# A change to a kernel

A Trainium2 kernel in raw Bass. Each change is traced through the code before it is run; then its result is given, and at the end why.

## The inputs

From the reference program:

~~~python
kernel_name = 'mk_seq_postln_d1_jaxref_r8_f10af3'
~~~

The reference program's inputs, by name, type and shape:

~~~text
L0_attn_x: float32 [4, 512, 128]
L0_attn_W_qkv: float32 [384, 128]
L0_attn_W_out: float32 [128, 128]
L0_ffn_gate_w: float32 [64, 128]
L0_ffn_gate_bias: float32 [64]
L0_ffn_Wg: float32 [64, 88, 128]
L0_ffn_Wu: float32 [64, 88, 128]
L0_ffn_Wd: float32 [64, 128, 88]
L0_ffn_Sg: float32 [176, 128]
L0_ffn_Su: float32 [176, 128]
L0_ffn_Sd: float32 [128, 176]
~~~

## The kernel

This version passes the check below. Parts that the changes do not touch are left out, as marked.

~~~python
from contextlib import ExitStack
import concourse.bass as bass
from concourse import mybir
TOK, E = 2048, 128
BATCH, SEQ = 4, 512
HEADS, HD = 16, 8
P = 128
NT = TOK // P
TPB = SEQ // P
NE, INTER = 64, 88
SHARED = 2 * INTER
GROUPS, TOPK, TOPG = 8, 8, 4
GE = NE // GROUPS
RSCALE = 2.5
SC = -(-SHARED // P)
RPC = P // NE
RC = INTER // RPC
NCH = SC + RC
SLOTS = 4
ROUNDS = RC // SLOTS
QB = TOK // 512
HA = HD + 1
HP = HA * HD
THIRDS = ((0, 6), (6, 5), (11, 5))
CW = 3 * P
NONE = -3.0e38
C_CAUSAL = 0
C_BMASK = C_CAUSAL + P
C_IDENT = C_BMASK + HEADS * HA
C_END = C_IDENT + P
def build(nc, x_tok, x_t, w_qkv, w_out, gate_w, gate_bias, w_chunks, consts, out):
    f32 = mybir.dt.float32
    f32r = mybir.dt.float32r
    ALU = mybir.AluOpType
    ACT = mybir.ActivationFunctionType
    AX = mybir.AxisListType
    ds = bass.ds
    ctx = ExitStack()
    with ctx:
        def sb(name, shape, dt=f32):
            return ctx.enter_context(nc.sbuf_tensor(name, shape, dt))
        def sem(name):
            return ctx.enter_context(nc.semaphore(name))
# ... lines 44 to 52 left out
        ident = cst[:, C_IDENT:C_IDENT + P]
# ... lines 54 to 81 left out
        sc = sb("sc", [P, TPB, NE])
# ... lines 83 to 90 left out
        gtop = sb("gtop", [P, TPB, GROUPS])
        gtake = sb("gtake", [P, TPB, GROUPS])
        gleft = sb("gleft", [P, TPB, GROUPS])
        gm = sb("gm", [P, TPB * GROUPS])
        sg4 = sb("sg4", [P, TPB * GROUPS, GE])
        top = sb("top", [P, TPB, TOPK])
        left = sb("left", [P, TPB, NE])
        wt = sb("wt", [P, TPB, NE])
        wsum = sb("wsum", [P, 3, TPB])
        rwd = sb("rwd", [P, TPB, NE, RPC])
        rt = sb("rt", [P, TOK])
        raw = sb("raw", [P, SLOTS, CW])
        wh = sb("wh", [P, SLOTS, CW], f32r)
        wl = sb("wl", [P, SLOTS, CW], f32r)
        ug = sb("ug", [P, 4, 512])
        hh = sb("hh", [P, 4, 512])
        hhi = sb("hhi", [P, 4, 512], f32r)
        hlo = sb("hlo", [P, 4, 512], f32r)
        osb = sb("osb", [P, QB, 512])
        bns2 = sb("bns2", [P, NT, 6])
        mv2 = sb("mv2", [P, NT, 2])
        vare2 = sb("vare2", [P, NT])
        std2 = sb("std2", [P, NT])
        rstd2 = sb("rstd2", [P, NT])
        shift2 = sb("shift2", [P, NT])
        yo = xtok
        bank = [ctx.enter_context(nc.psum_tensor(f"bank{i}", [P, 512], f32)) for i in range(8)]
# ... lines 118 to 120 left out
        bbk = bank[7]
# ... lines 122 to 135 left out
        s_vev = sem("s_vev")
# ... lines 137 to 165 left out
        s_lg = sem("s_lg")
        s_sig = sem("s_sig")
        s_sfc = sem("s_sfc")
        s_grp = sem("s_grp")
        s_rch = sem("s_rch")
        s_settled = sem("s_settled")
        s_rw = sem("s_rw")
        s_rtt = sem("s_rtt")
        s_idr = sem("s_idr")
        s_rte = sem("s_rte")
# ... lines 176 to 188 left out
        s_bn2 = sem("s_bn2")
        s_mv2 = sem("s_mv2")
        s_va2 = sem("s_va2")
        s_sd2 = sem("s_sd2")
        s_rs2 = sem("s_rs2")
        s_sh2 = sem("s_sh2")
        s_yo = sem("s_yo")
        s_out = sem("s_out")
        FIRST, SECOND, INNER, LAST = range(4)
        block = ctx.enter_context(nc.Block())
        @block.sync
        def _(sp):
            def load_x(t, b, c):
                sp.dma_start(xt[:, c, :], x_t[:, ds(t * P, P)]).then_inc(s_xt[c], 16)
            for c in range(3):
                load_x(c, 0, c)
            sp.dma_start(cst[:, :], consts).then_inc(s_cst, 16)
            load_x(3, 0, 3)
            sp.dma_start(wo[:, :], w_out).then_inc(s_small, 16)
            sp.dma_start(gw[:, :], gate_w).then_inc(s_small, 16)
            sp.dma_start(bias[:, :], gate_bias).then_inc(s_small, 16)
            sp.dma_start(xtok[:, :, :], x_tok).then_inc(s_xtok, 16)
            for ci in range(SLOTS):
                sp.dma_start(raw[:, ci, :], w_chunks[ci]).then_inc(s_raw[ci], 16)
            with sp.Fori(1, BATCH) as b:
                for c in range(4):
                    sp.wait_ge(s_proj, 4 * b + c - 3)
                    load_x(4 * b + c, b, c)
            def load_chunk(ci, k):
                sp.wait_ge(s_wh, ci - SLOTS + 1)
                sp.wait_ge(s_wl, ci - SLOTS + 1)
                sp.dma_start(raw[:, k, :], w_chunks[ds(ci, 1)].rearrange("a p n -> p (a n)"))\
                  .then_inc(s_raw[k], 16)
            with sp.Fori(1, NCH // SLOTS) as i:
                for k in range(SLOTS):
                    load_chunk(SLOTS * i + k, k)
            for k in range(NCH % SLOTS):
                load_chunk(NCH - NCH % SLOTS + k, k)
            for n in range(QB):
                sp.wait_ge(s_yo, 4 * (n + 1))
                sp.dma_start(out[:, 4 * n:4 * n + 4, :], yo[:, 4 * n:4 * n + 4, :]).then_inc(s_out, 16)
            sp.wait_ge(s_out, 16 * QB)
        @block.gpsimd
        def _(pool):
# ... lines 233 to 235 left out
            def outer(t, c, k):
                pool.wait_ge(s_fea, t + 1)
                pool.wait_ge(s_vev, t + 1)
                nc.gpsimd.tensor_tensor(
                    pr[:, k], fea[:, c, E:2 * E].rearrange("p (h d) -> p h d", h=HEADS).unsqueeze(2)
                    .to_broadcast([P, HEADS, HA, HD]),
                    vaug[:, c].unsqueeze(3).to_broadcast([P, HEADS, HA, HD]), ALU.mult).then_inc(s_pr, 1)
            def pairs(t, k):
                pool.wait_ge(s_qs, 3 * t + 3)
                v = qs[:, k].rearrange("p h a d -> p (h a) d")
                nc.gpsimd.tensor_tensor(hs[:, k], v[:, :, 0:HD // 2], v[:, :, HD // 2:HD], ALU.add)\
                    .then_inc(s_hs, 1)
            def finish(b):
                pool.wait_ge(s_x1te, b + 1)
                pool.wait_ge(s_x1h, b + 1)
                nc.gpsimd.tensor_tensor(x1tl[:, ds(512 * b, 512)], x1ts[:, :],
                                        x1th[:, ds(512 * b, 512)].bitcast(f32), ALU.subtract)\
                    .then_inc(s_x1l, 1)
            def biased(b):
                pool.wait_ge(s_sig, b + 1)
                nc.gpsimd.tensor_tensor(sfc[:, :, :].rearrange("p (t g) e -> p t (g e)", t=TPB), sc[:, :, :],
                                        bias[:, :].unsqueeze(1).to_broadcast([P, TPB, NE]), ALU.add)\
                    .then_inc(s_sfc, 1)
            def slot(b, c, kind):
                t = 4 * b + c
                if not (kind == LAST and c >= 2):
                    outer(t + 2, (c + 2) % 4, c % 2)
                if not (kind == LAST and c == 3):
                    pairs(t + 1, (c + 1) % 2)
                if c == 2 and kind != FIRST:
                    finish(b - 1)
                    biased(b - 1)
            outer(0, 0, 0)
            outer(1, 1, 1)
            pairs(0, 0)
            pool.wait_ge(s_small, 48)
            for c in range(4):
                slot(0, c, FIRST)
            slot(1, 0, SECOND)
            with pool.Fori(1, BATCH - 1) as b:
                for c in (1, 2, 3):
                    slot(b, c, INNER)
                slot(b + 1, 0, INNER)
            for c in (1, 2, 3):
                slot(BATCH - 1, c, LAST)
            def split_weights(ci, k):
                pool.wait_ge(s_wh, ci + 1)
                nc.gpsimd.tensor_tensor(wl[:, k, :], raw[:, k, :], wh[:, k, :].bitcast(f32),
                                        ALU.subtract).then_inc(s_wl, 1)
            def chunk(ci, j, last=False):
                for n in range(QB):
                    if n == 1 and not last:
                        split_weights(ci + 1, (j + 1) % SLOTS)
                    pool.wait_ge(s_hhi, 4 * ci + n + 1)
                    nc.gpsimd.tensor_tensor(hlo[:, n, :], hh[:, n, :], hhi[:, n, :].bitcast(f32),
                                            ALU.subtract).then_inc(s_hlo, 1)
# ... lines 292 to 302 left out
        def _(act):
            act.dma_start(wqkv[:, :], w_qkv).then_inc(s_wqkv, 16)
            act.wait_ge(s_ones, 4)
            def exps(t, c, queried=None):
                act.wait_ge(s_proj, t + 1)
                if queried is not None:
                    act.wait_ge(s_qt, queried)
                nc.scalar.activation(ex[:, c, :], pj[:, 0:2 * E], ACT.Exp).then_inc(s_ex, 1)
                nc.scalar.activation(re[:, c, :], pj[:, 0:2 * E], ACT.Relu).then_inc(s_re, 1)
                nc.scalar.activation(vaug[:, c, :, 0:HD],
                                     pj[:, 2 * E:3 * E].rearrange("p (h d) -> p h d", h=HEADS), ACT.Copy)\
                    .then_inc(s_vev, 1)
            def query(t, k):
                act.wait_ge(s_qt, t + 1)
                nc.scalar.activation(qt[:, k, :], qtb, ACT.Copy).then_inc(s_qte, 1)
            def out_transpose(t, k):
                act.wait_ge(s_aot, t + 1)
                nc.scalar.activation(aot[:, k, :], tbk[:, 0:P], ACT.Copy).then_inc(s_aote, 1)
            def deviation(b):
                act.wait_ge(s_vare, b + 1)
                nc.scalar.activation(std[:, :], vare[:, :], ACT.Sqrt).then_inc(s_std, 1)
            def normalise(b):
                act.wait_ge(s_shift, b + 1)
                for c in range(4):
                    nc.scalar.activation(x1s[:, c, :], xa[:, c, :], ACT.Identity, bias=shift[:, c:c + 1],
                                         scale=rstd[:, c:c + 1]).then_inc(s_x1, 1)
            def x1_transpose(b, src):
                act.wait_ge(s_x1t, b + 1)
                act.wait_ge(s_x1l, b + 1)
                nc.scalar.activation(x1ts[:, :], src[:, :], ACT.Copy).then_inc(s_x1te, 1)
                nc.scalar.activation(x1th[:, ds(512 * b, 512)], src[:, :], ACT.Copy).then_inc(s_x1h, 1)
            def scores(b, src):
                act.wait_ge(s_lg, b + 1)
                nc.scalar.activation(sc[:, :, :], src[:, 0:4 * NE].rearrange("p (c e) -> p c e", c=4), ACT.Sigmoid)\
                    .then_inc(s_sig, 1)
            def weights(b, src):
                act.wait_ge(s_rtt, b + 2)
                nc.scalar.activation(rt[:, ds(512 * b, 512)], src[:, :], ACT.Copy).then_inc(s_rte, 1)
            def slot(b, c, kind):
                t = 4 * b + c
                if not (kind == LAST and c >= 2):
                    exps(t + 2, (c + 2) % 4, t + 2)
                if not (kind == LAST and c == 3):
                    query(t + 1, (c + 1) % 2)
                if not (kind == FIRST and c == 0):
                    out_transpose(t - 1, (c + 1) % 2)
                if c == 1 and kind != FIRST:
                    normalise(b - 1)
                if c == 2 and kind != FIRST:
                    scores(b - 1, bbk)
                if c == 0 and kind != FIRST:
                    deviation(b - 1)
                    if kind != SECOND:
                        weights(b - 2, bbk)
                if c == 1 and kind != FIRST:
                    x1_transpose(b - 1, bbk)
            exps(0, 0)
            exps(1, 1)
            query(0, 0)
            act.wait_ge(s_cst, 16)
            nc.scalar.activation(identr[:, :], ident, ACT.Copy).then_inc(s_idr, 1)
            for c in range(4):
                slot(0, c, FIRST)
            slot(1, 0, SECOND)
            with act.Fori(1, BATCH - 1) as b:
                for c in (1, 2, 3):
                    slot(b, c, INNER)
                slot(b + 1, 0, INNER)
            for c in (1, 2, 3):
                slot(BATCH - 1, c, LAST)
            act.wait_ge(s_raw[0], 16)
            nc.scalar.activation(wh[:, 0, :], raw[:, 0, :], ACT.Copy).then_inc(s_wh, 1)
            out_transpose(NT - 1, 1)
            deviation(BATCH - 1)
            normalise(BATCH - 1)
            def split_weights(ci, k, loaded):
                act.wait_ge(s_raw[k], loaded)
                nc.scalar.activation(wh[:, k, :], raw[:, k, :], ACT.Copy).then_inc(s_wh, 1)
            def upper(u, n):
                act.wait_ge(s_h, u + 1)
                nc.scalar.activation(hhi[:, n, :], hh[:, n, :], ACT.Copy).then_inc(s_hhi, 1)
            def chunk(ci, j, i, first=False, last=False):
                for n in range(QB):
                    u = 4 * ci + n
                    act.wait_ge(s_g, u + 1)
                    nc.scalar.activation(gbk[n % 2][:, :], gbk[n % 2][:, :], ACT.Silu).then_inc(s_silu, 1)
                    if n == 0 and not last:
                        split_weights(ci + 1, (j + 1) % SLOTS, 16 * (i + (j + 1) // SLOTS + 1))
                    if not (first and n == 0):
                        upper(u - 1, (n + 3) % 4)
            x1_transpose(BATCH - 1, tbk)
            scores(BATCH - 1, tbk)
            weights(BATCH - 2, bbk)
            for ci in range(SC):
                chunk(ci, ci, 0, first=ci == 0)
            weights(BATCH - 1, ubk[0])
            with act.Fori(0, ROUNDS - 1) as i:
                for j in range(SC, SC + SLOTS):
                    chunk(SLOTS * i + j, j, i)
            for j in range(SC, SC + SLOTS):
                chunk(SLOTS * (ROUNDS - 1) + j, j, ROUNDS - 1, last=j == SC + SLOTS - 1)
            upper(4 * NCH - 1, 3)
            def sums_out(n):
                act.wait_ge(s_d, 4 * NCH - 3 + n)
                nc.scalar.activation(osb[:, n, :], ou[n][:, :], ACT.Copy).then_inc(s_osb[n], 1)
            sums_out(0)
            for n in range(QB):
                if n + 1 < QB:
                    sums_out(n + 1)
                act.wait_ge(s_va2, n + 1)
                nc.scalar.activation(std2[:, 4 * n:4 * n + 4], vare2[:, 4 * n:4 * n + 4], ACT.Sqrt)\
                    .then_inc(s_sd2, 1)
                act.wait_ge(s_sh2, n + 1)
                for t in range(4 * n, 4 * n + 4):
                    c = t % 4
                    nc.scalar.activation(yo[:, t, :], tails[n][:, P * c:P * c + P], ACT.Identity,
                                         bias=shift2[:, t:t + 1], scale=rstd2[:, t:t + 1]).then_inc(s_yo, 1)
        @block.vector
        def _(dve):
            V = nc.vector
            def elu(t, c):
                dve.wait_ge(s_re, t + 1)
                V.scalar_tensor_tensor(fea[:, c, :], ex[:, c, :], 1.0, re[:, c, :], ALU.min, ALU.add)\
                    .then_inc(s_fea, 1)
            def times_q(t, c, k, j):
                h0, m = THIRDS[j]
                dve.wait_ge(s_cum, 3 * t + j + 1)
                V.tensor_tensor(qs[:, k, h0:h0 + m],
                                cum[j][:, 0:HP * m].rearrange("p (h a d) -> p h a d", h=m, a=HA),
                                fea[:, c, HD * h0:HD * (h0 + m)].rearrange("p (h d) -> p h d", h=m)
                                .unsqueeze(2).to_broadcast([P, m, HA, HD]), ALU.mult).then_inc(s_qs, 1)
            def state(b, c):
                dve.wait_ge(s_st, 3 * b + c + 1)
                V.tensor_tensor(sm[:, c, :], sbk[:, 0:HEADS * HA], bmask, ALU.mult).then_inc(s_sm, 1)
            def total(t, k):
                dve.wait_ge(s_hs, t + 1)
                V.tensor_reduce(num[:, k].rearrange("p h a -> p (h a)"), hs[:, k], AX.X, ALU.add)\
                    .then_inc(s_num, 1)
            def with_state(t, b, c, k):
                dve.wait_ge(s_num, t + 1)
                if c:
                    dve.wait_ge(s_o, 3 * b + c)
                    V.tensor_tensor(nsum[:, k], ob[:, 0:HEADS * HA].rearrange("p (h a) -> p h a", h=HEADS),
                                    num[:, k], ALU.add).then_inc(s_nsum, 1)
            def denominator(b, c, k):
                if c:
                    dve.wait_ge(s_nsum, 3 * b + c)
                o = nsum[:, k] if c else num[:, k]
                V.tensor_scalar(den[:, k, :].unsqueeze(2), o[:, :, HD:HA], 1e-6, None, ALU.max).then_inc(s_den, 1)
            def reciprocal(t, k):
                dve.wait_ge(s_den, t + 1)
                V.reciprocal(rden[:, k, :], den[:, k, :]).then_inc(s_rden, 1)
            def divide(t, c, k):
                dve.wait_ge(s_rden, t + 1)
                o = nsum[:, k] if c else num[:, k]
                V.tensor_tensor(ao[:, k, :].rearrange("p (h d) -> p h d", h=HEADS), o[:, :, 0:HD],
                                rden[:, k, :].unsqueeze(2).to_broadcast([P, HEADS, HD]), ALU.mult)\
                    .then_inc(s_ao, 1)
            def residual(t, c):
                dve.wait_ge(s_y, t + 1)
                V.tensor_tensor(xa[:, c, :], tbk[:, P:2 * P], xtok[:, ds(t, 1), :].rearrange("p a e -> p (a e)"),
                                ALU.add).then_inc(s_xa, 1)
            def statistics(t, c):
                dve.wait_ge(s_xa, t + 1)
                V.bn_stats(bns[:, c, :], xa[:, c, :]).then_inc(s_bn, 1)
            def variance(b):
                half = E // 2
                dve.wait_ge(s_bn, 4 * b + 4)
                V.tensor_tensor(st[:, :, 0:1], bns[:, :, 1:2], bns[:, :, 4:5], ALU.add).then_inc(s_mv, 1)
                V.tensor_tensor(st[:, :, 1:2], bns[:, :, 1:2], bns[:, :, 4:5], ALU.subtract).then_inc(s_mv, 1)
                V.tensor_tensor(st[:, :, 2:3], bns[:, :, 2:3], bns[:, :, 5:6], ALU.add).then_inc(s_mv, 1)
                dve.wait_ge(s_mv, 6 * b + 3)
                V.tensor_scalar(mean[:, :].unsqueeze(2), st[:, :, 0:1], 0.5, None, ALU.mult).then_inc(s_mv, 1)
                V.tensor_tensor(st[:, :, 3:4], st[:, :, 1:2], st[:, :, 1:2], ALU.mult).then_inc(s_mv, 1)
                V.tensor_scalar(st[:, :, 4:5], st[:, :, 2:3], 0.5 / half, 1e-5, ALU.mult, ALU.add).then_inc(s_mv, 1)
                dve.wait_ge(s_mv, 6 * b + 6)
                V.scalar_tensor_tensor(vare[:, :].unsqueeze(2), st[:, :, 3:4], 0.25, st[:, :, 4:5],
                                       ALU.mult, ALU.add).then_inc(s_vare, 1)
            def scale(b):
                dve.wait_ge(s_std, b + 1)
                V.reciprocal(rstd[:, :], std[:, :]).then_inc(s_rstd, 1)
            def shifts(b):
                dve.wait_ge(s_rstd, b + 1)
                V.scalar_tensor_tensor(shift[:, :], mean[:, :], -1.0, rstd[:, :], ALU.mult, ALU.mult)\
                    .then_inc(s_shift, 1)
            STEPS = 13
            def add(ins):
                ins.then_inc(s_rch, 1)
            def settled(signal, value):
                dve.wait_ge(signal, value)
                dve.sem_inc(s_settled, 1)
            GSTEPS = 11
            def pairwise(out_, a, b_, op):
                V.tensor_tensor(out_, a, b_, op).then_inc(s_grp, 1)
            def group_1(b):
                dve.wait_ge(s_sfc, b + 1)
                pairwise(ta[:, :, :], sfc[:, :, 0:4], sfc[:, :, 4:8], ALU.max)
                pairwise(tb[:, :, :], sfc[:, :, 0:4], sfc[:, :, 4:8], ALU.min)
            def group_2(b):
                dve.wait_ge(s_grp, GSTEPS * b + 2)
                pairwise(tc[:, :, :], ta[:, :, 0:2], ta[:, :, 2:4], ALU.max)
                pairwise(td[:, :, :], ta[:, :, 0:2], ta[:, :, 2:4], ALU.min)
                pairwise(te[:, :, :], tb[:, :, 0:2], tb[:, :, 2:4], ALU.max)
            def group_3(b):
                dve.wait_ge(s_grp, GSTEPS * b + 5)
                pairwise(te[:, :, :], te[:, :, :], td[:, :, :], ALU.max)
                pairwise(ta[:, :, 0:1], tc[:, :, 0:1], tc[:, :, 1:2], ALU.max)
                pairwise(tb[:, :, 0:1], tc[:, :, 0:1], tc[:, :, 1:2], ALU.min)
            def group_4(b):
                dve.wait_ge(s_grp, GSTEPS * b + 8)
                pairwise(tf[:, :, :], te[:, :, 0:1], te[:, :, 1:2], ALU.max)
            def group_5(b):
                dve.wait_ge(s_grp, GSTEPS * b + 9)
                pairwise(tb[:, :, 0:1], tb[:, :, 0:1], tf[:, :, :], ALU.max)
            def group_6(b):
                dve.wait_ge(s_grp, GSTEPS * b + 10)
                pairwise(gs[:, :, :].rearrange("p t g -> p (t g)").unsqueeze(2), ta[:, :, 0:1], tb[:, :, 0:1], ALU.add)
            def route_1(b):
                settled(s_grp, GSTEPS * b + GSTEPS)
                for c in range(TPB):
                    last = V.max(gtop[:, c, :], gs[:, c, :])
                add(last)
            def route_2(b):
                dve.wait_ge(s_rch, STEPS * b + 1)
                add(V.tensor_copy(gtake[:, :, 0:TOPG], gtop[:, :, 0:TOPG]))
            def route_3(b):
                settled(s_rch, STEPS * b + 2)
                for c in range(TPB):
                    last = V.match_replace(gleft[:, c, :], gtake[:, c, :], gs[:, c, :], NONE)
                add(last)
            def route_4(b):
                dve.wait_ge(s_rch, STEPS * b + 3)
                add(V.tensor_scalar(gm[:, :], gleft[:, :, :].rearrange("p t g -> p (t g)"), NONE, None, ALU.is_equal))
            def route_5(b):
                dve.wait_ge(s_rch, STEPS * b + 4)
                add(V.tensor_tensor(sg4[:, :, :], sfc[:, :, :],
                                    gm[:, :].unsqueeze(2).to_broadcast([P, TPB * GROUPS, GE]), ALU.mult))
            def route_6(b):
                dve.wait_ge(s_rch, STEPS * b + 5)
                add(V.tensor_scalar(sg4[:, :, :], sg4[:, :, :], 0.0, None, ALU.add))
            sview = sg4[:, :, :].rearrange("p (t g) e -> p t (g e)", t=TPB)
            def route_7(b):
                settled(s_rch, STEPS * b + 6)
                for c in range(TPB):
                    last = V.max(top[:, c, :], sview[:, c, :])
                add(last)
            def route_8(b):
                settled(s_rch, STEPS * b + 7)
                for c in range(TPB):
                    last = V.match_replace(left[:, c, :], top[:, c, :], sview[:, c, :], NONE)
                add(last)
            def route_9(b):
                dve.wait_ge(s_rch, STEPS * b + 8)
                add(V.scalar_tensor_tensor(wt[:, :, :], left[:, :, :], NONE, sc[:, :, :], ALU.is_equal, ALU.mult))
            def route_10(b):
                dve.wait_ge(s_rch, STEPS * b + 9)
                add(V.tensor_reduce(wsum[:, 0, :], wt[:, :, :], AX.X, ALU.add))
            def route_11(b):
                dve.wait_ge(s_rch, STEPS * b + 10)
                add(V.tensor_scalar(wsum[:, 1, :], wsum[:, 0, :], 1e-20, None, ALU.add))
            def route_12(b):
                dve.wait_ge(s_rch, STEPS * b + 11)
                add(V.reciprocal(wsum[:, 2, :], wsum[:, 1, :]))
            def route_13(b):
                dve.wait_ge(s_rch, STEPS * b + 12)
                add(V.scalar_tensor_tensor(wt[:, :, :], wt[:, :, :], RSCALE,
                                           wsum[:, 2, :].unsqueeze(2).to_broadcast([P, TPB, NE]),
                                           ALU.mult, ALU.mult))
            def route_14(b):
                dve.wait_ge(s_rch, STEPS * b + 13)
                dve.wait_ge(s_rtt, b + 1)
                V.tensor_copy(rwd[:, :, :, :], wt[:, :, :].unsqueeze(3).to_broadcast([P, TPB, NE, RPC]))\
                    .then_inc(s_rw, 1)
            def slot(b, c, kind):
                t = 4 * b + c
                k, c1, k1 = c % 2, (c + 1) % 4, (c + 1) % 2
                norm = kind != FIRST
                groups = c == 3 and norm
                experts = c == 0 and kind == INNER
                running = not (kind == LAST and c == 3)
                if not (kind == LAST and c >= 2):
                    elu(t + 2, (c + 2) % 4)
                if groups:
                    group_1(b - 1)
                total(t, k)
                if groups:
                    group_2(b - 1)
                if c < 3:
                    state(b, c)
                if c == 1 and norm:
                    scale(b - 1)
                if experts:
                    route_6(b - 2)
                with_state(t, b, c, k)
                if groups:
                    group_3(b - 1)
                if c == 1 and norm:
                    shifts(b - 1)
                if running:
                    times_q(t + 1, c1, k1, 0)
                if experts:
                    route_7(b - 2)
                denominator(b, c, k)
                if groups:
                    group_4(b - 1)
                if running:
                    times_q(t + 1, c1, k1, 1)
                if experts:
                    route_8(b - 2)
                if groups:
                    group_5(b - 1)
                reciprocal(t, k)
                if running:
                    times_q(t + 1, c1, k1, 2)
                if experts:
                    route_9(b - 2)
                if groups:
                    group_6(b - 1)
                divide(t, c, k)
                if experts:
                    route_10(b - 2)
                if not (kind == FIRST and c == 0):
                    if c == 1 and norm:
                        dve.wait_ge(s_x1, 4 * b)
                    if groups:
                        route_1(b - 1)
                    residual(t - 1, (c + 3) % 4)
                    if groups:
                        route_2(b - 1)
                    if experts:
                        route_11(b - 2)
                    statistics(t - 1, (c + 3) % 4)
                if experts:
                    route_12(b - 2)
                if groups:
                    route_3(b - 1)
                if c == 0 and norm:
                    variance(b - 1)
                if groups:
                    route_4(b - 1)
                    route_5(b - 1)
                if experts:
                    route_13(b - 2)
                    route_14(b - 2)
            V.memset(gtake[:, :, TOPG:GROUPS], -NONE)
            elu(0, 0)
            elu(1, 1)
            for j in range(3):
                times_q(0, 0, 0, j)
            dve.wait_ge(s_cst, 16)
            dve.wait_ge(s_xtok, 16)
            for c in range(4):
                slot(0, c, FIRST)
            slot(1, 0, SECOND)
            with dve.Fori(1, BATCH - 1) as b:
                for c in (1, 2, 3):
                    slot(b, c, INNER)
                slot(b + 1, 0, INNER)
            for c in (1, 2, 3):
                slot(BATCH - 1, c, LAST)
            residual(NT - 1, 3)
            statistics(NT - 1, 3)
            route_6(BATCH - 2)
            variance(BATCH - 1)
            route_7(BATCH - 2)
            route_8(BATCH - 2)
            scale(BATCH - 1)
            route_9(BATCH - 2)
            shifts(BATCH - 1)
            route_10(BATCH - 2)
            route_11(BATCH - 2)
            route_12(BATCH - 2)
            route_13(BATCH - 2)
            route_14(BATCH - 2)
            def shared_unit(u):
                n = u % 4
                dve.wait_ge(s_u, u + 1)
                V.tensor_copy(ug[:, n, :], ubk[n % 2][:, :]).then_inc(s_ur, 1)
                dve.wait_ge(s_ur, u + 1)
                dve.wait_ge(s_silu, u + 1)
                V.tensor_tensor(hh[:, n, :], gbk[n % 2][:, :], ug[:, n, :], ALU.mult).then_inc(s_h, 1)
            last = BATCH - 1
            shared_unit(0)
            group_1(last)
            group_2(last)
            shared_unit(1)
            group_3(last)
            group_4(last)
            group_5(last)
            group_6(last)
            shared_unit(2)
            route_1(last)
            route_2(last)
            route_3(last)
            route_4(last)
            shared_unit(3)
# ... lines 699 to 712 left out
            def chunk(ci):
                for n in range(QB):
                    u = 4 * ci + n
                    dve.wait_ge(s_u, u + 1)
                    V.tensor_tensor(ug[:, n, :], ubk[n % 2][:, :], rt[:, 512 * n:512 * n + 512], ALU.mult)\
                        .then_inc(s_ur, 1)
                    dve.wait_ge(s_ur, u + 1)
                    dve.wait_ge(s_silu, u + 1)
                    V.tensor_tensor(hh[:, n, :], gbk[n % 2][:, :], ug[:, n, :], ALU.mult).then_inc(s_h, 1)
            dve.wait_ge(s_rte, BATCH)
            with dve.Fori(0, ROUNDS) as i:
                for j in range(SC, SC + SLOTS):
                    chunk(SLOTS * i + j)
            for n in range(QB):
# ... lines 727 to 734 left out
                dve.wait_ge(s_mv2, 4 * n + 4)
                V.tensor_scalar(vare2[:, q].unsqueeze(2), mv2[:, q, 1:2], 1e-5, None, ALU.add).then_inc(s_va2, 1)
                dve.wait_ge(s_sd2, n + 1)
                V.reciprocal(rstd2[:, q], std2[:, q]).then_inc(s_rs2, 1)
# ... lines 739 to 742 left out
        def _(pe):
            mm = nc.tensor.matmul
            def project(t, c, nth, first, t_query=None):
                pe.wait_ge(s_xt[c], 16 * nth)
                if not first:
                    pe.wait_ge(s_vev, t)
                if t_query is not None:
                    pe.wait_ge(s_qte, t_query)
                mm(pj[:, 0:3 * E], xt[:, c, :], wqkv[:, :], start=True, stop=True).then_inc(s_proj, 1)
            def query(t, c):
                pe.wait_ge(s_fea, t + 1)
                nc.tensor.transpose(qtb, fea[:, c, 0:E], ident).then_inc(s_qt, 1)
            def running(t, k, first):
                pe.wait_ge(s_pr, t + 1)
                for j, (h0, m) in enumerate(THIRDS):
                    if not first:
                        pe.wait_ge(s_qs, 3 * t + j - 2)
                    mm(cum[j][:, 0:HP * m], causal, pr[:, k, h0:h0 + m].rearrange("p h a d -> p (h a d)"),
                       start=True, stop=True).then_inc(s_cum, 1)
            def sums(b, c, first):
                t = 4 * b + c
                if c:
                    pe.wait_ge(s_qte, t + 1)
                    pe.wait_ge(s_sm, 3 * b + c)
                    if not (first and c == 1):
                        pe.wait_ge(s_nsum, 3 * b + c - 1)
                    mm(ob[:, 0:HEADS * HA], qt[:, c % 2, :], sm[:, c - 1, :], start=True, stop=True)\
                        .then_inc(s_o, 1)
                if c < 3:
                    if c == 0 and not first:
                        pe.wait_ge(s_sm, 3 * b)
                    elif c == 0:
                        pe.wait_ge(s_vev, t + 1)
                        pe.wait_ge(s_fea, t + 1)
                    mm(sbk[:, 0:HEADS * HA], fea[:, c, E:2 * E],
                       vaug[:, c].rearrange("p h a -> p (h a)"), start=(c == 0), stop=True,
                       skip_group_check=True).then_inc(s_st, 1)
            def out_transpose(t, k, first=False):
                pe.wait_ge(s_ao, t + 1)
                if not first:
                    pe.wait_ge(s_xa, t)
                nc.tensor.transpose(tbk[:, 0:P], ao[:, k, :], ident).then_inc(s_aot, 1)
            def output(t, k):
                pe.wait_ge(s_aote, t + 1)
                mm(tbk[:, P:2 * P], aot[:, k, :], wo[:, :], start=True, stop=True).then_inc(s_y, 1)
            def x1_transpose(b, dst):
                pe.wait_ge(s_x1, 4 * b + 4)
                for c in range(4):
                    last = nc.tensor.transpose(dst[:, P * c:P * c + P], x1s[:, c, :], ident)
                last.then_inc(s_x1t, 1)
            def logits(b, dst):
                pe.wait_ge(s_x1te, b + 1)
                pe.wait_ge(s_x1h, b + 1)
                for c in range(4):
                    last = mm(dst[:, NE * c:NE * c + NE], x1ts[:, P * c:P * c + P], gw[:, :], start=True, stop=True)
                last.then_inc(s_lg, 1)
            def weights(b, dst):
                pe.wait_ge(s_rw, b + 1)
                for c in range(4):
                    last = nc.tensor.transpose(dst[:, P * c:P * c + P],
                                               rwd[:, c].rearrange("p e r -> p (e r)"), ident)
                last.then_inc(s_rtt, 1)
            def slot(b, c, kind):
                t = 4 * b + c
                if not (kind == LAST and c >= 2):
                    project(t + 2, (c + 2) % 4, b + 1 + (c >= 2), False, t + 1)
                if not (kind == LAST and c == 3):
                    if kind == LAST and c == 2:
                        pe.wait_ge(s_vev, NT)
                        pe.wait_ge(s_qte, t + 1)
                    query(t + 1, (c + 1) % 4)
                if not (kind == FIRST and c == 0):
                    out_transpose(t - 1, (c + 1) % 2, kind == FIRST and c == 1)
                sums(b, c, kind == FIRST)
                if c == 2 and kind != FIRST:
                    logits(b - 1, bbk)
                if not (kind == LAST and c == 3):
                    running(t + 1, (c + 1) % 2, False)
                if not (kind == FIRST and c == 0):
                    output(t - 1, (c + 1) % 2)
                if c == 1 and kind != FIRST:
                    x1_transpose(b - 1, bbk)
                if c == 0 and kind == INNER:
                    weights(b - 2, bbk)
            pe.sem_inc(s_rtt, 1)
            pe.wait_ge(s_wqkv, 16)
            project(0, 0, 1, True)
            project(1, 1, 1, False)
            pe.wait_ge(s_cst, 16)
            pe.wait_ge(s_vev, 2)
            query(0, 0)
            running(0, 0, True)
            pe.wait_ge(s_small, 48)
            for c in range(4):
                slot(0, c, FIRST)
            slot(1, 0, SECOND)
            with pe.Fori(1, BATCH - 1) as b:
                for c in (1, 2, 3):
                    slot(b, c, INNER)
                slot(b + 1, 0, INNER)
            for c in (1, 2, 3):
                slot(BATCH - 1, c, LAST)
            def product(dst, k, col, hi, lo, start, stop):
                mm(dst, wh[:, k, col:col + P], hi, start=start, stop=False, skip_group_check=True)
                mm(dst, wh[:, k, col:col + P], lo, start=False, stop=False, skip_group_check=True)
                return mm(dst, wl[:, k, col:col + P], hi, start=False, stop=stop, skip_group_check=True)
            def down(u, k, n):
                pe.wait_ge(s_hlo, u + 1)
                product(ou[n][:, :], k, 2 * P, hhi[:, n, :], hlo[:, n, :], False, True).then_inc(s_d, 1)
            LAG = 3
            def gate_up(u, k, n):
                xs = slice(512 * n, 512 * n + 512)
                product(gbk[n % 2][:, :], k, 0, x1th[:, xs], x1tl[:, xs], True, True).then_inc(s_g, 1)
                product(ubk[n % 2][:, :], k, P, x1th[:, xs], x1tl[:, xs], True, True).then_inc(s_u, 1)
            def residual(n):
                xs = slice(512 * n, 512 * n + 512)
                if n == 0:
                    pe.wait_ge(s_idr, 1)
                    pe.wait_ge(s_vev, NT)
                elif n == 1:
                    pe.wait_ge(s_sm, 3 * BATCH)
                elif n == 2:
                    pe.wait_ge(s_nsum, 3 * BATCH)
                else:
                    pe.wait_ge(s_sig, BATCH)
                mm(ou[n][:, :], identr[:, :], x1th[:, xs], start=True, stop=False, skip_group_check=True)
                mm(ou[n][:, :], identr[:, :], x1tl[:, xs], start=False, stop=False, skip_group_check=True)
            def chunk(ci, j, n0=0):
                pe.wait_ge(s_wh, ci + 1)
                pe.wait_ge(s_wl, ci + 1)
                for n in range(n0, QB):
                    u = 4 * ci + n
                    if j == 0 and n == 3:
                        residual(3)
                    pe.wait_ge(s_h, u - 1)
                    gate_up(u, j % SLOTS, n)
                    if 4 * j + n >= LAG:
                        down(u - LAG, (4 * j + n - LAG) // 4 % SLOTS, (n - LAG) % 4)
            pe.wait_ge(s_qs, 3 * NT)
            pe.wait_ge(s_qte, NT)
            pe.wait_ge(s_wl, 1)
            gate_up(0, 0, 0)
            out_transpose(NT - 1, 1)
            residual(0)
            output(NT - 1, 1)
            residual(1)
            residual(2)
            x1_transpose(BATCH - 1, tbk)
            logits(BATCH - 1, tbk)
            weights(BATCH - 2, bbk)
            pe.wait_ge(s_rte, BATCH - 1)
            gate_up(1, 0, 1)
            pe.wait_ge(s_x1l, BATCH + 1)
            chunk(0, 0, 2)
            chunk(1, 1)
            pe.wait_ge(s_ur, 4 * SC - 1)
            weights(BATCH - 1, ubk[0])
            pe.wait_ge(s_rte, BATCH)
            with pe.Fori(0, ROUNDS) as i:
                for j in range(SC, SC + SLOTS):
                    chunk(SLOTS * i + j, j)
            def tail(n, hidden):
                pe.wait_ge(s_osb[n], 1)
                pe.wait_ge(s_h, hidden)
                for c in range(4):
                    last = nc.tensor.transpose(tails[n][:, P * c:P * c + P], osb[:, n, P * c:P * c + P], ident)
                last.then_inc(s_ot, 1)
# ... lines 910 to 921 left out
    def rows_to_columns(w, first, count, at):
        full = np.zeros((count * P, E), np.float32)
        full[:w.shape[0]] = w
        chunks[first:first + count, :, at:at + P] = full.reshape(count, P, E).transpose(0, 2, 1)
# ... lines 926 to 937 left out
    scale = float(HD) ** -0.5
# ... lines 939 to 951 left out
def kernel(**inputs):
    import concourse.bacc as _bacc
    from concourse.bass_utils import run_bass_kernel_spmd as _run
    nc = _bacc.Bacc("TRN2", target_bir_lowering=False, num_devices=1)
    arrays, args = {}, []
    for name, a in layouts(**inputs).items():
        arrays[f"in_{name}"] = a
        args.append(nc.dram_tensor(f"in_{name}", a.shape, mybir.dt.from_np(a.dtype), kind="ExternalInput").ap())
    o = nc.dram_tensor("out_x", (BATCH, SEQ, E), mybir.dt.float32, kind="ExternalOutput").ap()
    build(nc, *args, o.rearrange("b (j p) e -> p (b j) e", p=P))
    r = _run(nc, [arrays], core_ids=[0])
    return r.results[0]["out_x"]
~~~

## The check

Each version is built for the chip and then run in the instruction-level simulator with its race detector on. The run must end, and the outputs must be finite and agree with the reference within bounds. A version can fail by a data race, a semaphore race, a deadlock, NaN or inf, wrong values, a read of memory that it has not written, or a refusal by the build. The simulator fills memory that was never written with NaN and refuses most reads of bytes that still belong to an earlier tile.

## Change 1, to the kernel above

~~~diff
--- before.py
+++ after.py
@@ -97,7 +97,7 @@
         left = sb("left", [P, TPB, NE])
         wt = sb("wt", [P, TPB, NE])
         wsum = sb("wsum", [P, 3, TPB])
-        rwd = sb("rwd", [P, TPB, NE, RPC])
+        rwd = sb("rwd", [P, NT, NE, RPC])
         rt = sb("rt", [P, TOK])
         raw = sb("raw", [P, SLOTS, CW])
         wh = sb("wh", [P, SLOTS, CW], f32r)
@@ -260,11 +260,12 @@
                 t = 4 * b + c
                 if not (kind == LAST and c >= 2):
                     outer(t + 2, (c + 2) % 4, c % 2)
+                if c == 3 and kind != FIRST:
+                    biased(b - 1)
                 if not (kind == LAST and c == 3):
                     pairs(t + 1, (c + 1) % 2)
                 if c == 2 and kind != FIRST:
                     finish(b - 1)
-                    biased(b - 1)
             outer(0, 0, 0)
             outer(1, 1, 1)
             pairs(0, 0)
@@ -336,12 +337,12 @@
                 nc.scalar.activation(sc[:, :, :], src[:, 0:4 * NE].rearrange("p (c e) -> p c e", c=4), ACT.Sigmoid)\
                     .then_inc(s_sig, 1)
             def weights(b, src):
-                act.wait_ge(s_rtt, b + 2)
+                act.wait_ge(s_rtt, b + 1)
                 nc.scalar.activation(rt[:, ds(512 * b, 512)], src[:, :], ACT.Copy).then_inc(s_rte, 1)
             def slot(b, c, kind):
                 t = 4 * b + c
-                if not (kind == LAST and c >= 2):
-                    exps(t + 2, (c + 2) % 4, t + 2)
+                if not (kind == LAST):
+                    exps(t + 3, (c + 3) % 4, t + 2)
                 if not (kind == LAST and c == 3):
                     query(t + 1, (c + 1) % 2)
                 if not (kind == FIRST and c == 0):
@@ -349,15 +350,14 @@
                 if c == 1 and kind != FIRST:
                     normalise(b - 1)
                 if c == 2 and kind != FIRST:
+                    x1_transpose(b - 1, bbk)
+                if c == 3 and kind != FIRST:
                     scores(b - 1, bbk)
                 if c == 0 and kind != FIRST:
                     deviation(b - 1)
-                    if kind != SECOND:
-                        weights(b - 2, bbk)
-                if c == 1 and kind != FIRST:
-                    x1_transpose(b - 1, bbk)
             exps(0, 0)
             exps(1, 1)
+            exps(2, 2)
             query(0, 0)
             act.wait_ge(s_cst, 16)
             nc.scalar.activation(identr[:, :], ident, ACT.Copy).then_inc(s_idr, 1)
@@ -372,7 +372,9 @@
                 slot(BATCH - 1, c, LAST)
             act.wait_ge(s_raw[0], 16)
             nc.scalar.activation(wh[:, 0, :], raw[:, 0, :], ACT.Copy).then_inc(s_wh, 1)
+            weights(0, bbk)
             out_transpose(NT - 1, 1)
+            weights(1, bbk)
             deviation(BATCH - 1)
             normalise(BATCH - 1)
             def split_weights(ci, k, loaded):
@@ -570,8 +572,7 @@
                                            ALU.mult, ALU.mult))
             def route_14(b):
                 dve.wait_ge(s_rch, STEPS * b + 13)
-                dve.wait_ge(s_rtt, b + 1)
-                V.tensor_copy(rwd[:, :, :, :], wt[:, :, :].unsqueeze(3).to_broadcast([P, TPB, NE, RPC]))\
+                V.tensor_copy(rwd[:, ds(TPB * b, TPB), :, :], wt[:, :, :].unsqueeze(3).to_broadcast([P, TPB, NE, RPC]))\
                     .then_inc(s_rw, 1)
             def slot(b, c, kind):
                 t = 4 * b + c
@@ -582,68 +583,63 @@
                 running = not (kind == LAST and c == 3)
                 if not (kind == LAST and c >= 2):
                     elu(t + 2, (c + 2) % 4)
-                if groups:
-                    group_1(b - 1)
                 total(t, k)
-                if groups:
-                    group_2(b - 1)
                 if c < 3:
                     state(b, c)
                 if c == 1 and norm:
                     scale(b - 1)
                 if experts:
-                    route_6(b - 2)
+                    route_3(b - 2)
                 with_state(t, b, c, k)
-                if groups:
-                    group_3(b - 1)
                 if c == 1 and norm:
                     shifts(b - 1)
+                if experts:
+                    route_4(b - 2)
                 if running:
                     times_q(t + 1, c1, k1, 0)
                 if experts:
-                    route_7(b - 2)
+                    route_5(b - 2)
                 denominator(b, c, k)
-                if groups:
-                    group_4(b - 1)
                 if running:
                     times_q(t + 1, c1, k1, 1)
                 if experts:
-                    route_8(b - 2)
+                    route_6(b - 2)
                 if groups:
-                    group_5(b - 1)
+                    group_1(b - 1)
                 reciprocal(t, k)
                 if running:
                     times_q(t + 1, c1, k1, 2)
                 if experts:
-                    route_9(b - 2)
+                    route_7(b - 2)
                 if groups:
-                    group_6(b - 1)
+                    group_2(b - 1)
                 divide(t, c, k)
                 if experts:
-                    route_10(b - 2)
+                    route_8(b - 2)
+                if groups:
+                    group_3(b - 1)
                 if not (kind == FIRST and c == 0):
                     if c == 1 and norm:
                         dve.wait_ge(s_x1, 4 * b)
+                    residual(t - 1, (c + 3) % 4)
+                    if experts:
+                        route_9(b - 2)
                     if groups:
-                        route_1(b - 1)
-                    residual(t - 1, (c + 3) % 4)
-                    if groups:
-                        route_2(b - 1)
-                    if experts:
-                        route_11(b - 2)
+                        group_4(b - 1)
+                        group_5(b - 1)
                     statistics(t - 1, (c + 3) % 4)
-                if experts:
-                    route_12(b - 2)
-                if groups:
-                    route_3(b - 1)
                 if c == 0 and norm:
                     variance(b - 1)
-                if groups:
-                    route_4(b - 1)
-                    route_5(b - 1)
                 if experts:
+                    route_10(b - 2)
+                    route_11(b - 2)
+                    route_12(b - 2)
                     route_13(b - 2)
                     route_14(b - 2)
+                if groups:
+                    group_6(b - 1)
+                    route_1(b - 1)
+                    route_2(b - 1)
             V.memset(gtake[:, :, TOPG:GROUPS], -NONE)
             elu(0, 0)
             elu(1, 1)
@@ -660,20 +656,24 @@
                 slot(b + 1, 0, INNER)
             for c in (1, 2, 3):
                 slot(BATCH - 1, c, LAST)
+            before, last = BATCH - 2, BATCH - 1
             residual(NT - 1, 3)
+            route_3(before)
             statistics(NT - 1, 3)
-            route_6(BATCH - 2)
-            variance(BATCH - 1)
-            route_7(BATCH - 2)
-            route_8(BATCH - 2)
-            scale(BATCH - 1)
-            route_9(BATCH - 2)
-            shifts(BATCH - 1)
-            route_10(BATCH - 2)
-            route_11(BATCH - 2)
-            route_12(BATCH - 2)
-            route_13(BATCH - 2)
-            route_14(BATCH - 2)
+            route_4(before)
+            variance(last)
+            route_5(before)
+            route_6(before)
+            route_7(before)
+            scale(last)
+            route_8(before)
+            shifts(last)
+            route_9(before)
+            route_10(before)
+            route_11(before)
+            route_12(before)
+            route_13(before)
+            route_14(before)
             def shared_unit(u):
                 n = u % 4
                 dve.wait_ge(s_u, u + 1)
@@ -681,7 +681,6 @@
                 dve.wait_ge(s_ur, u + 1)
                 dve.wait_ge(s_silu, u + 1)
                 V.tensor_tensor(hh[:, n, :], gbk[n % 2][:, :], ug[:, n, :], ALU.mult).then_inc(s_h, 1)
-            last = BATCH - 1
             shared_unit(0)
             group_1(last)
             group_2(last)
@@ -800,36 +799,34 @@
                 pe.wait_ge(s_rw, b + 1)
                 for c in range(4):
                     last = nc.tensor.transpose(dst[:, P * c:P * c + P],
-                                               rwd[:, c].rearrange("p e r -> p (e r)"), ident)
+                                               rwd[:, TPB * b + c].rearrange("p e r -> p (e r)"), ident)
                 last.then_inc(s_rtt, 1)
             def slot(b, c, kind):
                 t = 4 * b + c
-                if not (kind == LAST and c >= 2):
-                    project(t + 2, (c + 2) % 4, b + 1 + (c >= 2), False, t + 1)
+                if kind != LAST:
+                    project(t + 3, (c + 3) % 4, b + 1 + (c >= 1), False, t + 1)
                 if not (kind == LAST and c == 3):
-                    if kind == LAST and c == 2:
+                    if kind == LAST:
                         pe.wait_ge(s_vev, NT)
                         pe.wait_ge(s_qte, t + 1)
                     query(t + 1, (c + 1) % 4)
                 if not (kind == FIRST and c == 0):
                     out_transpose(t - 1, (c + 1) % 2, kind == FIRST and c == 1)
+                if c == 2 and kind != FIRST:
+                    x1_transpose(b - 1, bbk)
                 sums(b, c, kind == FIRST)
+                if not (kind == LAST and c == 3):
+                    running(t + 1, (c + 1) % 2, False)
                 if c == 2 and kind != FIRST:
                     logits(b - 1, bbk)
-                if not (kind == LAST and c == 3):
-                    running(t + 1, (c + 1) % 2, False)
                 if not (kind == FIRST and c == 0):
                     output(t - 1, (c + 1) % 2)
-                if c == 1 and kind != FIRST:
-                    x1_transpose(b - 1, bbk)
-                if c == 0 and kind == INNER:
-                    weights(b - 2, bbk)
-            pe.sem_inc(s_rtt, 1)
             pe.wait_ge(s_wqkv, 16)
             project(0, 0, 1, True)
             project(1, 1, 1, False)
+            project(2, 2, 1, False)
             pe.wait_ge(s_cst, 16)
-            pe.wait_ge(s_vev, 2)
+            pe.wait_ge(s_vev, 3)
             query(0, 0)
             running(0, 0, True)
             pe.wait_ge(s_small, 48)
@@ -882,13 +879,18 @@
             pe.wait_ge(s_qte, NT)
             pe.wait_ge(s_wl, 1)
             gate_up(0, 0, 0)
+            pe.wait_ge(s_sig, BATCH - 1)
+            weights(0, bbk)
             out_transpose(NT - 1, 1)
             residual(0)
             output(NT - 1, 1)
             residual(1)
             residual(2)
+            pe.wait_ge(s_rte, 1)
+            weights(1, bbk)
             x1_transpose(BATCH - 1, tbk)
             logits(BATCH - 1, tbk)
+            pe.wait_ge(s_rte, 2)
             weights(BATCH - 2, bbk)
             pe.wait_ge(s_rte, BATCH - 1)
             gate_up(1, 0, 1)
~~~

### Trace

**Step 1. Hunks, in the diff's order.**
1. `rwd` grows from TPB=4 to NT=16 tile rows, 2048 to 8192 bytes per partition.
2. Pool: `biased(b-1)` moves from c=2 to c=3, between `outer` and `pairs` (`sfc`, `s_sig`, `s_sfc`).
3. ACT: `weights` waits `b + 1` on `s_rtt`. `exps` runs three tiles ahead (`ex`, `re`, `vaug`, `pj`). `x1_transpose` moves to c=2, `scores` to c=3, and in-loop `weights` goes.
4. ACT prologue gains `exps(2, 2)`; its tail gains `weights(0)` and `weights(1)`.
5. DVE: `route_14` loses its `s_rtt` wait and writes `rwd` at `ds(TPB * b, TPB)`.
6. DVE slot: groups run later; routes 1-2 stay in c=3, and 3-14 run in the next batch's c=0. The tail starts at `route_3(before)`.
7. PE: `project` runs three ahead. `x1_transpose` moves to c=2 and `logits` goes after `running`. In-loop `weights` and the initial `s_rtt` increment go; the tail gains two `weights` with waits on `s_sig` and `s_rte`.

**Step 2. Space and the `rwd` operand.** Growth is 6144 bytes per partition. Several allocations are left out, so no total can be formed; the printed buffers are far below 208 KiB. In the loop `route_14(b-2)` is called for batches 0 and 1 and writes rows 0-3 and 4-7; the tail writes rows 8-11, and batch 3 would use 12-15. Output and broadcast input are both [P,4,64,2]. PE reads `rwd[:, TPB * b + c]` after `pe.wait_ge(s_rw, b + 1)`. No row is written twice, so the removed `s_rtt` wait guarded a reuse that no longer exists.

**Step 3. Project indices.** Prologue: tiles 0, 1, 2. Slot 0 projects tile 3 with `nth` = 1, and `load_x(3, 0, 3)` supplies it. Slot t=1 projects tile 4 from xt[0] with nth 2. Slot t=11 (b=2, c=3) projects tile 14, nth 4. Slot (3,0) is INNER and projects tile 15, nth 4. LAST slots project none, so all 16 appear once. Sync reloads after `s_proj >= 4b+c-3`, the projection of the slot's old tile.

**Step 4. Does `exps` a slot earlier overwrite `vaug`, `ex` or `re`?** In slot t, tile t+3 replaces tile t-1. ACT waits `s_qt >= t+2`, given by `query(t+1)` in PE slot t. Before it on PE stand `sums(t-1)` (slot t-1) and `running(t-1)` (slot t-2, which waited `s_pr >= t`, hence pool's `outer(t-1)`). The Trainium skill states that matmuls complete in program order. `query(t+1)` also waits `s_fea >= t+2`, covering `elu(t-1)`. At t=1: tile 4 waits `s_qt >= 3`, after `sums(0)`. Closed.

**Step 5. Does `pr` lose a guard?** `outer(t+2)` overwrites the slot that `running(t)` reads. Its `s_vev >= t+3` now implies only `query(t)`, which precedes `running(t)` on PE, so that path no longer orders the pair. Its other wait, `s_fea >= t+3`, comes from `elu(t+2)` in DVE slot t, queued after slot t-1's `times_q(t, ..., 2)`, which waited `s_cum >= 3t+3`. That increment comes from `running(t)`'s third matmul. For t=0, `elu(2)` follows the three initial `times_q(0, 0, 0, j)`. The access is ordered.

**Step 6. Does `elu(t+2)` overwrite `fea` of tile t-2 too early?** Its `s_re >= t+3` implies `s_qt >= t+1`, from `query(t)` in PE slot t-1. By then `sums(t-2)`, `query(t-2)` and the `s_pr` wait of `running(t-2)` have passed. `times_q(t-2)` is earlier on DVE, and `total(t-1)` in slot t-1 waited `s_hs >= t`, from `pairs(t-1)`, which waited `s_qs >= 3t`, so it is complete. Nothing remains open there.

**Step 7. The `pj` bank.** The definition of `qtb` is left out; suppose it shares that bank. `project(t+3)` waits `s_vev >= t+3` and `s_qte >= t+1`, so ACT is idle on the bank; `query(t+1)` follows, and ACT reads only after `s_proj >= t+4` and `s_qt >= t+2`. In the prologue `pe.wait_ge(s_vev, 3)` precedes `query(0, 0)`. In LAST, c=1 and c=2 wait `s_vev >= NT` and `s_qte >= t+1`. No overlap.

**Step 8. `bbk` and the moved transpose.** PE (b,2) waits `s_x1 >= 4b`; `normalise(b-1)` on ACT (b,1) follows `scores(b-2)` on ACT (b-1,3), so the old logits were read. `logits` waits `s_x1te` and `s_x1h`; `scores` waits `s_lg`. `x1ts` is rewritten only after `s_x1l >= b`, and its logits read was seen by the earlier `scores`. The initial `s_x1l` increment is unprinted; the change leaves its count alone.

**Step 9. `sc` and `sfc` with later routes.** `route_9(b-2)` and `route_5(b-2)` run in DVE (b,0). `scores(b-1)` needs `s_lg`, hence `normalise(b-1)`, hence `shifts(b-1)` in DVE (b,1), after both. `biased(b-1)` follows through `s_sig`. `gs` is rewritten by `group_6` in (b,3), after `route_3` in (b,0). ScalarE and VectorE queues are strict FIFO by the skill's PSUM page, and dependent routes keep their own waits.

**Step 10. Route counts.** Groups give 2, 5, 8, 9, 10, 11 in order. Batch 0: routes 1-2 in (1,3), 3-14 in (2,0), reaching `s_rch` 13 before batch 1's `route_1` in (2,3). Batch 1 ends in (3,0) at 26; batch 2 starts in (3,3) and finishes in the tail.

**Step 11. Can slot c=3 cycle?** DVE stops at `group_1` for `s_sfc`. Pool reaches `biased` after `outer(t+2)`, which needs this slot's `elu`, already issued. ACT's `scores` needs PE's `project`, `query` and `out_transpose(t-1)`, which use DVE slot c=2 results, plus slot c=2 `logits`. `pairs(t+1)` needs the later `times_q` and stands after `biased`. In c=2, pool's `finish` follows `pairs`, and ACT's transpose copy needs only PE work and an earlier `s_x1l`. No cycle.

**Step 12. Tail.** PE waits `s_sig >= 3`, so `scores(2)` has read `bbk`. `weights(0)` gives `s_rtt` 1; ACT copies it, `s_rte` 1, then `out_transpose(15)` lets `output` go. PE's `residual(1)` and `residual(2)` need only DVE LAST work. After `s_rte >= 1` comes `weights(1)`; ACT copies it before `deviation(3)` and `normalise(3)`. PE then transposes batch 3 and waits `s_rte >= 2` before `weights(2)`, whose `s_rw` 3 comes from DVE's tail. ACT's `weights(2)` waits 3 and the last waits 4, matching four increments without the initial one. DVE lines 699 to 712 are left out; `last` is still defined before them.

**Step 13. Forecast.** The riskiest new access is pool's overwrite of `pr` now that `s_vev` arrives a slot sooner; `pool.wait_ge(s_fea, t + 1)`, behind the `s_cum` wait in `times_q`, closes it. No fault was found, so a pass is expected.

Verdict before the run: it passes the check (chance of passing: 88 in 100).

### Result

The version failed with a data race.

~~~text
RaceCondition: Single-core race (core 0)
WRITE(sc) without proper synchronization with prior op READ(sc) which is DVE instruction #327, but this WRITE is only synchronized with DVE instructions through #326.
Prior Instruction I-1551 : DVE TensorScalarPtr wait:S[s_rch]>=34 out=[dt.float32@wt_set:[[256, 128], [1, 256]]] in=[dt.float32@left_set:[[256, 128], [1, 256]], -300000000000000000000000000000000000000, dt.float32@sc_set:[[256, 128], [1, 256]]] op0=AluOpType.is_equal reverse0=False op1=AluOpType.mult reverse1=False apply_transpose=False is_tensor_scalar_addr=False is_scalar_tensor_tensor=True is_tensor_tensor_scan=False negate_second_output=False  update:S[s_rch]++1
Current Instruction I-665 : ACT Activation wait:S[s_lg]>=4 out=[dt.float32@sc_set:[[256, 128], [1, 256]]] in=[dt.float32@bank3_set:[[512, 128], [1, 256]], 0, 1, 0] func=ActivationFunctionType.Sigmoid  update:S[s_sig]++1
~~~

## Trying a fix

The READ is `route_9(before)`: `s_rch` 34 is 13*2+8, batch 2, DVE instruction #327. The WRITE is ACT's `scores(BATCH - 1, tbk)`, waiting `s_lg` 4. That logits signal follows `x1_transpose(BATCH - 1, tbk)`, `normalise(BATCH - 1)` and the `s_shift` 4 of `shifts(last)`. The change's tail puts `shifts(last)` directly before `route_9(before)`, so the chain reaches only #326. Before the change, `route_9` stood first. The repair must let the chain to `scores` cover that read. Swapping the two calls does this without another wait or count. In the loop, `route_9(b - 2)` in c=0 already precedes `shifts(b - 1)` in c=1; `route_5(before)`, which reads `sfc`, also stands before the tail's `shifts`.

~~~diff
--- before.py
+++ after.py
@@ -668,6 +668,6 @@
             scale(last)
             route_8(before)
+            route_9(before)
             shifts(last)
-            route_9(before)
             route_10(before)
             route_11(before)
~~~

With `route_9(before)` ahead of `shifts(last)`, the `s_shift` signal covers the read of `sc`, as in the passing kernel. `route_9` waits only for `s_rch` 34, supplied by `route_8(before)` on the same engine, so no cycle is added and no count or space changes. The remaining risk is a fault later in the tail that the first one hid, around the new `weights` calls on `bbk` or in left-out lines. A pass is likely. Chance of passing: 90 in 100.

The patched version passed the check.

The run confirms that the swap cures the race and that the check finds no second fault behind it; the patched version was not run on a chip. The swap adds no wait, but `normalise(BATCH - 1)` and the transposes after it now also follow `route_9(before)`, though only `scores` needs that. It gives up the change's earlier place for `shifts(last)`, one line of the tail. Another place to mend is ACT: a wait for `s_rch` of at least 35 (13*2+9, which `route_9(before)` gives) before `scores(BATCH - 1, tbk)` would order that write after the read and keep `shifts(last)` where the change put it.

## Why change 1 failed

The rule comes from the message: a write must be ordered, through semaphores, after another engine's earlier read of the same bytes. A signal from an instruction that stands before the read does not cover it. Before the change `route_9(BATCH - 2)` stood ahead of `shifts(BATCH - 1)`, and that order was the protection.

On a chip the engines are unsynchronised except by semaphores (the architecture page of the Trainium skill), so an overtaking write would mix batch 3 scores into `wt`. The long PE and ACT chain probably lets `route_9` finish first; not run, so harm is unclear.

The trace in hindsight. Step 9 is where the trace stopped short: "`scores(b-1)` needs `s_lg`, hence `normalise(b-1)`, hence `shifts(b-1)` in DVE (b,1), after both." That holds for the slots. The trace never checked it in the unrolled tail, where `scores(BATCH - 1, tbk)` plays the same part.

The diff prints `shifts(last)` directly followed by `route_9(before)`, while the removed lines have `route_9(BATCH - 2)` first. Applying step 9's own chain with b-1 = 3 to those two lines would have shown the gap; the patched version restores the old order of the two.

Step 12 walked the tail for `bbk`, `s_rtt` and `s_rte`, but never asked about `sc`. Step 13 then ranked `pr` as the riskiest access; the wait chain given for it in step 5 does hold.

To carry over. When a change reorders an unrolled tail, redo the buffer-reuse argument there rather than carrying it over from the loop. For each read moved past the instruction whose semaphore starts the next overwrite's chain, check that some wait still covers that read.
